# A change to a kernel

A Trainium2 kernel in raw Bass. Each change is traced through the code before it is run; then its result is given, and at the end why.

## The inputs

From the reference program:

~~~python
kernel_name = 'mk_adaln_d1_jaxref_r8_9bf67d'
~~~

The reference program's inputs, by name, type and shape:

~~~text
L0_attn_x: float32 [4, 256, 256]
L0_attn_Wq: float32 [256, 256]
L0_attn_bq: float32 [256]
L0_attn_Wk: float32 [256, 256]
L0_attn_bk: float32 [256]
L0_attn_Wv: float32 [256, 256]
L0_attn_bv: float32 [256]
L0_attn_Wo: float32 [256, 256]
L0_attn_bo: float32 [256]
L0_ffn_gate_kernel: float32 [256, 8]
L0_ffn_w0_kernel: float32 [8, 256, 512]
L0_ffn_w1_kernel: float32 [8, 256, 512]
L0_ffn_wo_kernel: float32 [8, 512, 256]
L0_c: float32 [4, 256]
L0_wmod: float32 [256, 1536]
~~~

## The kernel

This version passes the check below. Parts that the changes do not touch are left out, as marked.

~~~python
from contextlib import ExitStack
import concourse.bass as bass
from concourse import mybir
F32 = mybir.dt.float32
F32R = mybir.dt.float32r
BF16 = mybir.dt.bfloat16
I32 = mybir.dt.int32
U32 = mybir.dt.uint32
ALU = mybir.AluOpType
ACT = mybir.ActivationFunctionType
AX = mybir.AxisListType
P = 128
B, L, D = 4, 256, 256
HEADS, DH = 16, 16
NE, F = 8, 512
KC = D // P
QT = L // P
T = B * QT
NG = HEADS // 2
HR = 64
K_MAX = 3 * DH
K_SUB = K_MAX + 2
FC = F // P
NT = (2 * B * L + NE * (P - 1)) // P
TOK, E1, W2, DW = range(4)
EPS = 1e-5
def adaln_block(nc, x, wq, bq, wk, bk, wv, bv, wo, bo, gate, w0, w1, wout, cT, wmod, out):
    ctx = ExitStack()
    with ctx:
        top = [16512]
        def at(name, shape, dt, offset):
            return nc.alloc_sbuf_tensor_at(name, shape, dt, offset=offset)
        def sb(name, shape, dt):
            n = 4 if dt != BF16 else 2
            for s in shape[1:]:
                n *= s
            t = at(name, shape, dt, top[0])
            top[0] += (n + 31) // 32 * 32
            return t
        def sem(name):
            return ctx.enter_context(nc.semaphore(name))
# ... lines 42 to 81 left out
        on = at("on", [P, QT, D], F32, late + 20480)
        ohi = at("ohi", [P, KC, L], F32R, late + 22528)
        olo = at("olo", [P, KC, L], F32R, late + 24576)
        rden = sb("rden", [P, HEADS], F32)
        h2r = sb("h2r", [P, QT, D], F32)
        info = sb("info", [P, QT, 4], F32)
        pad_info = sb("pad_info", [P, 4], F32)
        h2T = sb("h2T", [P, KC, L], F32)
        iota8 = sb("iota8", [P, NE], F32)
        region = sb("region", [P, NE], F32)
        steps = sb("steps", [P, NE], F32)
        ones8 = sb("ones8", [P, NE], F32)
        tile_no = sb("tile_no", [P, NT], F32)
        tile_row = sb("tile_row", [P, NT], F32)
        token = sb("token", [P, T], F32)
        pad_row = sb("pad_row", [P, 1], F32)
        upper = sb("upper", [P, P], BF16)
        ones_bf = sb("ones_bf", [P, P], BF16)
        lg = sb("lg", [P, QT, NE], F32)
# ... lines 101 to 107 left out
        picked = sb("picked", [P, T, NE], BF16)
        pos = sb("pos", [P, QT, NE], F32)
        slotf = sb("slotf", [P, QT, 2], F32)
        slot = sb("slot", [P, QT, 2], U32)
        count = sb("count", [P, NE], F32)
        tiles = sb("tiles", [P, NE], F32)
        tend = sb("tend", [P, NE], F32)
# ... lines 115 to 117 left out
        pick = sb("pick", [P, NT, NE], F32)
        prod = sb("prod", [P, NT, NE], F32)
        texp = sb("texp", [P, NT], F32)
        tbase = sb("tbase", [P, NT], F32)
        tcount = sb("tcount", [P, NT], F32)
        trow = sb("trow", [P, NT], F32)
        valid = sb("valid", [P, NT], F32)
        gidx = sb("gidx", [P, NT], U32)
        texp_i = sb("texp_i", [P, NT], I32)
        gcur = [sb(f"gcur{i}", [P, 1], U32) for i in range(2)]
        ecur = [sb(f"ecur{i}", [P, 1], F32) for i in range(2)]
        tok = [sb(f"tok{i}", [P, 1], U32) for i in range(2)]
        wgt = [sb(f"wgt{i}", [P, 1], F32) for i in range(2)]
        wtmp = [sb(f"wtmp{i}", [P, 1], F32) for i in range(2)]
        tokg = [sb(f"tokg{i}", [P, 1], U32) for i in range(2)]
        inf = [sb(f"inf{i}", [P, 4], F32) for i in range(2)]
        xg = [sb(f"xg{i}", [P, D], F32) for i in range(2)]
        xT = [sb(f"xT{i}", [P, KC, P], F32) for i in range(2)]
        act0 = [sb(f"act0{i}", [P, F], F32) for i in range(2)]
        inter = [sb(f"inter{i}", [P, F], F32) for i in range(2)]
        iT = [sb(f"iT{i}", [P, FC, P], F32) for i in range(2)]
        ys = [sb(f"ys{i}", [P, D], F32) for i in range(2)]
        acc = sb("acc", [P, T, D], F32)
        assert top[0] <= nc.sbuf_usable_end, top[0]
        ps_s = [ctx.enter_context(nc.psum_tensor(f"ps_s{i}", [P, 2, L], F32)) for i in range(2)]
        ps_t = [ctx.enter_context(nc.psum_tensor(f"ps_t{i}", [P, 2, QT * L], F32)) for i in range(2)]
        ps_pv = ctx.enter_context(nc.psum_tensor("ps_pv", [P, 2, L], F32))
        ps_w = ctx.enter_context(nc.psum_tensor("ps_w", [P, 512], F32))
# ... lines 146 to 149 left out
        ps_x = ps_w[:, 0:KC * P].rearrange("p (k t) -> p k t", k=KC)
        ps_i = ps_pv[:].rearrange("p a b -> p (a b)")
        ps_y = [ps_s[i][:, 0, :] for i in range(2)]
        info_d = nc.dram_tensor("routed", (NE * B * L + P, 4), F32, kind="Internal").ap()
        h2_d = nc.dram_tensor("h2_rows", (B * L + P, D), F32, kind="Internal").ap()
        acc_d = nc.dram_tensor("mixture_sums", (B * L + P, D), F32, kind="Internal").ap()
        scratch = nc.dram_tensor("qk_scratch", (B, 4, D, L), F32, kind="Internal").ap()
        mod_d = nc.dram_tensor("mod_scratch", (4, B, D), F32, kind="Internal").ap()
# ... lines 158 to 206 left out
        wo_ps = sem("wo_ps")
# ... lines 208 to 212 left out
        pad_out = sem("pad_out")
# ... lines 214 to 224 left out
        slot_ok = sem("slot_ok")
        routed = sem("routed")
        count_ps = sem("count_ps")
        plan_ok = sem("plan_ok")
# ... lines 229 to 232 left out
        act0_ok = sem("act0_ok")
        inter_ok = sem("inter_ok")
        i_ps = sem("i_ps")
        cur_ok = sem("cur_ok")
        tokg_ok = sem("tokg_ok")
        inf_in = [sem(f"inf_in{i}") for i in range(2)]
        h2_out = sem("h2_out")
        zeros_out = sem("zeros_out")
        pool_waited = sem("pool_waited")
        tok_ok = sem("tok_ok")
        wtmp_ok = sem("wtmp_ok")
        pos_ok = sem("pos_ok")
        iT_ok = sem("iT_ok")
        y_ps = sem("y_ps")
        wgt_ok = sem("wgt_ok")
        ys_ok = sem("ys_ok")
# ... lines 249 to 252 left out
        def landed(b):
            return 64 * (b // 2 + 1)
        block = ctx.enter_context(nc.Block())
        @block.sync
        def _(sp):
            def rows(w):
                return w.rearrange("(k p) n -> p k n", p=P)
# ... lines 260 to 274 left out
            sp.dma_start(acc_d.rearrange("(t p) d -> p t d", p=P),
                         h2T[:, 0, :].unsqueeze(1).broadcast_to([P, T + 1, D])).then_inc(pad_out, 16)
            sp.dma_start(h2_d[B * L:B * L + P], h2T[:, 0, :]).then_inc(pad_out, 16)
            n = (NE * B * L + P) * 4 // P
            sp.dma_start(info_d.rearrange("(p r) c -> p (r c)", p=P),
                         h2T[:].rearrange("p k t -> p (k t)")[:, 0:n]).then_inc(zeros_out, 16)
            sp.wait_ge(zeros_out, 16)
            sp.dma_start(info_d[NE * B * L:NE * B * L + P], pad_info[:]).then_inc(pad_out, 16)
            sp.wait_ge(mrow_ok, 3)
            for i, (r, c) in ((GA, (32, 0)), (SBI, (32, D)), (CB1, (64, 0)), (GB, (64, D))):
                sp.dma_start(mod_d[i], mrow[r:r + B, c:c + D]).then_inc(mod_out, 16)
# ... lines 286 to 306 left out
            def maxima(b):
                p = b % 2
                sp.wait_ge(mhi_ok, b + 1)
                sp.wait_ge(mlo_ok, b + 1)
                for hp in range(2):
                    for i in range(2):
                        r = HR * hp + K_MAX + i
                        sp.dma_start(qs[r:r + 1, p, :, :].bitcast(F32),
                                     mneg[NG * hp:NG * hp + NG, i, :].bitcast(F32)).then_inc(m_in[p], 16)
            def experts(first, n):
                for e in range(first, first + n):
                    for i, w in enumerate((w0, w1)):
                        sp.dma_start(w01[:, e, :, F * i:F * i + F], rows(w[e])).then_inc(w01_in, 16)
# ... lines 320 to 329 left out
            for e in range(NE):
                sp.dma_start(wex[:, e], wout[e].rearrange("(m p) d -> p m d", p=P)).then_inc(wex_in, 16)
            sp.wait_ge(y_added[0], 16 * ((NT + 1) // 2))
            sp.wait_ge(y_added[1], 16 * (NT // 2))
            for b in range(B):
                sp.dma_start(acc[:, QT * b:QT * b + QT, :],
                             acc_d[L * b:L * b + L].rearrange("(t p) d -> p t d", p=P)).then_inc(acc_in[b], 16)
            for b in range(B):
                sp.wait_ge(res_ok, b + 1)
# ... lines 339 to 342 left out
        def _(pool):
            chain = [0]
            def link(ins):
                chain[0] += 1
                ins.then_inc(pool_chain, 1)
                pool.wait_ge(pool_chain, chain[0])
            link(nc.gpsimd.memset(ident[:], 0.0))
            nc.gpsimd.affine_select(out=ident[:], in_=ident[:], compare_op=ALU.not_equal, fill=1.0, base=0,
                                    pattern=[[-1, P]], channel_multiplier=1).then_inc(ident_ok, 1)
            link(nc.gpsimd.memset(mhalf[:], -0.5))
            nc.gpsimd.memset(va[:], 1.0).then_inc(ones_ok, 1)
            for p in range(2):
                nc.gpsimd.memset(ks[:, p].bitcast(F32), 1.0).then_inc(ones_ok, 1)
            for t, pattern, base, mult in ((iota8[:], [[1, NE]], 0, 0), (region[:], [[B * L, NE]], 0, 0),
                                           (steps[:], [[P, NE]], 0, 0), (tile_no[:], [[1, NT]], 0, 0),
                                           (tile_row[:], [[P, NT]], 0, 1), (token[:], [[P, T]], 0, 1),
                                           (pad_row[:], [[0, 1]], NE * B * L, 1)):
                nc.gpsimd.iota(t, pattern, base=base, channel_multiplier=mult, allow_small_or_imprecise_dtypes=True)
            link(nc.gpsimd.memset(upper[:], 1.0))
            nc.gpsimd.affine_select(out=upper[:], in_=upper[:], compare_op=ALU.is_gt, fill=0.0, base=0,
                                    pattern=[[1, P]], channel_multiplier=-1)
            nc.gpsimd.memset(ones8[:], 1.0)
            nc.gpsimd.memset(ones_bf[:], 1.0).then_inc(const_ok, 1)
            link(nc.gpsimd.memset(pad_info[:], 0.0))
            nc.gpsimd.iota(pad_info[:, TOK:TOK + 1], [[0, 1]], base=B * L, channel_multiplier=1,
                           allow_small_or_imprecise_dtypes=True).then_inc(pad_ok, 1)
            nc.gpsimd.memset(h2T[:], 0.0).then_inc(pad_ok, 1)
            def rsqrt(ln, b):
                pool.wait_ge(var_ok, B * ln + b + 1)
                s = slice(QT * b, QT * b + QT)
                nc.gpsimd.tensor_tensor(rstd[:, ln, s], veps[:, ln, s], mhalf[:], ALU.pow).then_inc(rstd_ok, 1)
            for b in range(B):
                rsqrt(0, b)
            pool.wait_ge(gates_in, 64)
            pool.wait_ge(small_in, 80)
            for b in range(B):
                link(nc.gpsimd.tensor_tensor(gbo[:], bo_b[:], gates[:, GA, b, :], ALU.mult))
                pool.wait_ge(h1n_ok, b + 1)
                for t in range(QT):
                    last = nc.gpsimd.tensor_tensor(xs[:, QT * b + t, :], xs[:, QT * b + t, :], gbo[:], ALU.add)
                    link(last)
                pool.sem_inc(xb_ok, 1)
            def modulate(b):
                rsqrt(1, b)
                pool.wait_ge(h2n_ok, b + 1)
                h = h2r[:]
                for i, op in ((CB1, ALU.mult), (SBI, ALU.add)):
                    g = gates[:, i, b, :].unsqueeze(1).broadcast_to([P, QT, D])
                    last = nc.gpsimd.tensor_tensor(h, h, g, op)
                    if op == ALU.mult:
                        link(last)
                last.then_inc(h2_ok, 1)
                pool.wait_ge(h2_ok, b + 1)
                pool.dma_start(h2_d[L * b:L * b + L].rearrange("(t p) d -> p t d", p=P), h).then_inc(h2_out, 16)
            def route(b):
                pool.wait_ge(slot_ok, b + 1)
                if b == 0:
                    pool.wait_ge(pad_out, 48)
                for t in range(QT):
                    for c in range(2):
                        nc.gpsimd.indirect_dma_start(
                            out=info_d, out_offset=bass.IndirectOffsetOnAxis(ap=slot[:, t, c:c + 1], axis=0),
                            in_=info[:, t, :], in_offset=None).then_inc(routed, 16)
            for b in range(B):
                modulate(b)
                route(b)
            def apart():
                pool.sem_inc(pool_waited, 1)
            def fetch(j, par):
                nc.gpsimd.tensor_copy(gcur[par][:], gidx[:, bass.ds(j, 1)]).then_inc(cur_ok, 1)
                nc.gpsimd.tensor_copy(ecur[par][:], texp[:, bass.ds(j, 1)]).then_inc(cur_ok, 1)
                pool.wait_ge(cur_ok, 2 * j + 2)
                apart()
                nc.gpsimd.indirect_dma_start(
                    out=inf[par][:], out_offset=None, in_=info_d,
                    in_offset=bass.IndirectOffsetOnAxis(ap=gcur[par][:], axis=0)).then_inc(inf_in[par], 16)
            def gather(i, par, wait=True):
                j = 2 * i + par
                pool.wait_ge(inf_in[par], 16 * i + 16)
                apart()
                nc.gpsimd.tensor_copy(tokg[par][:], inf[par][:, TOK:TOK + 1]).then_inc(tokg_ok, 1)
                pool.wait_ge(tokg_ok, j + 1)
                if wait:
                    pool.wait_ge(x_ps, j - 1)
                apart()
                nc.gpsimd.indirect_dma_start(
                    out=xg[par][:], out_offset=None, in_=h2_d,
                    in_offset=bass.IndirectOffsetOnAxis(ap=tokg[par][:], axis=0)).then_inc(xg_in[par], 16)
            def weigh(i, par):
                j = 2 * i + par
                g = inf[par]
                nc.gpsimd.tensor_copy(tok[par][:], g[:, TOK:TOK + 1]).then_inc(tok_ok, 1)
                nc.gpsimd.tensor_scalar(wtmp[par][:], g[:, E1:E1 + 1], ecur[par][:], g[:, DW:DW + 1],
                                        ALU.is_equal, ALU.mult).then_inc(wtmp_ok, 1)
                pool.wait_ge(wtmp_ok, j + 1)
                apart()
                nc.gpsimd.tensor_tensor(wgt[par][:], wtmp[par][:], g[:, W2:W2 + 1], ALU.add).then_inc(wgt_ok, 1)
            def add_rows(i, par):
                j = 2 * i + par
                pool.wait_ge(ys_ok, j + 3)
                pool.wait_ge(tok_ok, j + 1)
                if not isinstance(i, int) or i + par:
                    pool.wait_ge(y_added[1 - par], 16 * i + 16 * par)
                apart()
                nc.gpsimd.indirect_dma_start(
                    out=acc_d, out_offset=bass.IndirectOffsetOnAxis(ap=tok[par][:], axis=0),
                    in_=ys[par][:], in_offset=None, compute_op=ALU.add).then_inc(y_added[par], 16)
            pool.wait_ge(routed, 64 * B)
            pool.wait_ge(h2_out, 16 * B)
            pool.wait_ge(plan_ok, 1)
            fetch(0, 0)
            fetch(1, 1)
            gather(0, 0, wait=False)
            gather(0, 1, wait=False)
            weigh(0, 0)
            fetch(2, 0)
            n = (NT - 3) // 2
            def two_tiles(i):
                for par in range(2):
                    gather(i + 1, par)
                    add_rows(i, par)
                    weigh(i + par, 1 - par)
                    fetch(2 * i + par + 3, 1 - par)
            two_tiles(0)
            with pool.Fori(1, n) as i:
                two_tiles(i)
            gather(n + 1, 0)
            add_rows(n, 0)
            weigh(n, 1)
            add_rows(n, 1)
            weigh(n + 1, 0)
            add_rows(n + 1, 0)
        @block.scalar
        def _(act):
            act.wait_ge(c_in, 16)
            nc.scalar.activation(sc[:], cT_sb[:], ACT.Silu).then_inc(silu_ok, 1)
            def project(b):
                act.wait_ge(hT_ps, b + 1)
                act.wait_ge(modT_ok, 1)
                if b:
                    act.wait_ge(h_ok, b)
                for k in range(KC):
                    nc.scalar.activation(hT[:, k, :], ps_wk[:, k, :], ACT.Identity, scale=modT[:, 2 + k, b:b + 1],
                                         bias=modT[:, k, b:b + 1]).then_inc(hT_ok, 1)
                act.wait_ge(small_in, 80)
                for i, (done, ready) in enumerate(((q_ps, qhi_ok), (k_ps, khi_ok))):
                    act.wait_ge(done, b + 1)
                    if b:
                        act.wait_ge(qk_out[(b - 1) % 2], landed(b - 1))
                    for m in range(KC):
                        last = nc.scalar.activation(qk[:, 2 * i, m, :], ps_qk[i][:, m, :], ACT.Identity,
                                                    bias=bqk[:, i, m:m + 1])
                    last.then_inc(ready, 1)
            def maxima(b):
                act.wait_ge(mT_ps, b + 1)
                if b:
                    act.wait_ge(m_in[(b - 1) % 2], landed(b - 1))
                nc.scalar.activation(mneg[:, 0, :], ps_w[0:HEADS, 0:L], ACT.Copy, scale=-1.0).then_inc(mhi_ok, 1)
            def exponentials(b, g):
                u = NG * b + g
                act.wait_ge(t_ps, u + 1)
                if u >= 4:
                    act.wait_ge(pv_ps, u // 2 - 1)
                nc.scalar.activation(probs[:, g % 4], ps_t[g % 2][:], ACT.Exp, scale=1.0 / DH).then_inc(exp_ok, 1)
            def keep_o(b, half):
                act.wait_ge(pv_ps, 4 * b + 2 * half + 2)
                if b:
                    act.wait_ge(tr1_ps, QT * b)
                nc.scalar.activation(oT[:, 2 * half:2 * half + 2, :], ps_pv[:], ACT.Copy).then_inc(oT_ok, 1)
            def split_o(b):
                act.wait_ge(tr2_ps, b + 1)
                if b:
                    act.wait_ge(wo_ps, b)
                nc.scalar.activation(ohi[:], ps_wk, ACT.Copy).then_inc(ohi_ok, 1)
            def keep_h2T(b):
                act.wait_ge(h2T_ps, b + 1)
                if b:
                    act.wait_ge(lg_ps, b)
                else:
                    act.wait_ge(pad_out, 48)
                nc.scalar.activation(h2T[:], ps_wk, ACT.Copy).then_inc(h2T_ok, 1)
            def exp_gap(b):
                act.wait_ge(dlt_ok, b + 1)
                nc.scalar.activation(edlt[:], dlt[:], ACT.Exp).then_inc(edlt_ok, 1)
# ... lines 527 to 550 left out
            def keep_x(i, par):
                j = 2 * i + par
                act.wait_ge(x_ps, j + 1)
                nc.scalar.activation(xT[par][:], ps_x, ACT.Copy).then_inc(xT_ok, 1)
            def silu(i, par):
                j = 2 * i + par
                act.wait_ge(hid_ps, j + 1)
                act.wait_ge(inter_ok, j + 1)
                nc.scalar.activation(act0[par][:], ps_h[par][:, 0, :], ACT.Silu).then_inc(act0_ok, 1)
            def scale_y(i, par):
                j = 2 * i + par
                act.wait_ge(y_ps, j + 1)
                act.wait_ge(wgt_ok, j + 1)
                if not isinstance(i, int) or i:
                    act.wait_ge(y_added[par], 16 * i)
                nc.scalar.activation(ys[par][:], ps_y[par], ACT.Copy, scale=wgt[par][:]).then_inc(ys_ok, 1)
            act.sem_inc(ys_ok, 2)
            keep_x(0, 0)
            keep_x(0, 1)
            silu(0, 0)
            n = (NT - 3) // 2
            def two_tiles(i):
                for par in range(2):
                    silu(i + par, 1 - par)
                    scale_y(i, par)
                    keep_x(i + 1, par)
# ... lines 577 to 586 left out
        def _(dve):
            chain = [0]
            def link(ins):
                chain[0] += 1
                ins.then_inc(dve_chain, 1)
                dve.wait_ge(dve_chain, chain[0])
            def variance(ln, b):
                for t in range(QT):
                    link(nc.vector.bn_stats(stats[:, t, :], xs[:, QT * b + t, :]))
                    link(nc.vector.bn_aggr(mv[:, ln, QT * b + t, :], stats[:, t, :]))
                nc.vector.tensor_scalar(veps[:, ln, QT * b:QT * b + QT], mv[:, ln, QT * b:QT * b + QT, 1],
                                        EPS, None, ALU.add).then_inc(var_ok, 1)
            def normalise(b):
                dve.wait_ge(rstd_ok, b + 1)
                if b:
                    dve.wait_ge(hT_ps, b)
                for t in range(QT):
                    i = QT * b + t
                    last = nc.vector.tensor_scalar(h1n[:, t, :], xs[:, i, :], mv[:, 0, i, 0:1], rstd[:, 0, i:i + 1],
                                                   ALU.subtract, ALU.mult)
                last.then_inc(h1n_ok, 1)
# ... lines 608 to 630 left out
            def row_max(b, u):
                hp, qt, gg = u % 2, u // 8, u // 2 % 4
                dve.wait_ge(s_ps, 16 * b + u + 1)
                nc.vector.reduce_max(mx[:, b % 2, qt, NG * hp + 2 * gg:NG * hp + 2 * gg + 2], ps_s[hp][:],
                                     AX.X).then_inc(mx_ok, 1)
            def maxima(b):
                dve.wait_ge(mhi_ok, b + 1)
                nc.vector.scalar_tensor_tensor(out=mneg[:, 1, :], in0=ps_w[0:HEADS, 0:L], scalar=-1.0,
                                               in1=mneg[:, 0, :].bitcast(F32), op0=ALU.mult,
                                               op1=ALU.subtract).then_inc(mlo_ok, 1)
            def divide(b, qt):
                o = ps_w[:].rearrange("p (h c) -> p h c", h=HEADS)
                dve.wait_ge(tr1_ps, QT * b + qt + 1)
                link(nc.vector.reciprocal(rden[:], o[:, :, DH]))
                nc.vector.tensor_tensor(on[:, qt, :].rearrange("p (h d) -> p h d", h=HEADS), o[:, :, 0:DH],
                                        rden[:].unsqueeze(2).broadcast_to([P, HEADS, DH]),
                                        ALU.mult).then_inc(on_ok, 1)
            def split_o(b):
                dve.wait_ge(ohi_ok, b + 1)
                nc.vector.tensor_tensor(olo[:], ps_wk, ohi[:].bitcast(F32), ALU.subtract).then_inc(olo_ok, 1)
            def residual(b):
                dve.wait_ge(wo_ps, b + 1)
                dve.wait_ge(xb_ok, b + 1)
                ga = gates[:, GA, b, :].unsqueeze(1).broadcast_to([P, QT, D])
                link(nc.vector.tensor_tensor(on[:], ps_wk, ga, ALU.mult))
                s = xs[:, QT * b:QT * b + QT, :]
                nc.vector.tensor_tensor(s, on[:], s, ALU.add).then_inc(x2_ok, 1)
                dve.wait_ge(x2_ok, b + 1)
                variance(1, b)
            def normalise2(b):
                dve.wait_ge(rstd_ok, B + b + 1)
                if b:
                    dve.wait_ge(h2_out, 16 * b)
                    dve.wait_ge(h2T_ps, b)
                for t in range(QT):
                    i = QT * b + t
                    last = nc.vector.tensor_scalar(h2r[:, t, :], xs[:, i, :], mv[:, 1, i, 0:1], rstd[:, 1, i:i + 1],
                                                   ALU.subtract, ALU.mult)
                last.then_inc(h2n_ok, 1)
            def choose(b):
# ... lines 671 to 674 left out
                for t in range(QT):
                    link(nc.vector.max(m8[:, t, :], lg[:, t, :]))
                    link(nc.vector.max_index(i8[:, t, :], m8[:, t, :], lg[:, t, :]))
                nc.vector.tensor_tensor(dlt[:], m8[:, :, 1], m8[:, :, 0], ALU.subtract).then_inc(dlt_ok, 1)
                link(nc.vector.tensor_copy(e12[:], i8[:, :, 0:2]))
                for t in range(QT):
# ... lines 681 to 683 left out
                nc.vector.tensor_tensor(picked[:, QT * b:QT * b + QT, :], hot[:, :, 0, :], hot[:, :, 1, :],
                                        ALU.add).then_inc(picked_ok, 1)
            def weigh(b):
                dve.wait_ge(edlt_ok, b + 1)
                if b:
                    dve.wait_ge(routed, 64 * b)
                nc.vector.tensor_copy(info[:, :, TOK], token[:, QT * b:QT * b + QT])
                nc.vector.tensor_copy(info[:, :, E1], e12[:, :, 0])
                link(nc.vector.tensor_scalar(wsum[:], edlt[:], 1.0, None, ALU.add))
                link(nc.vector.reciprocal(wsum[:], wsum[:]))
                link(nc.vector.tensor_tensor(info[:, :, W2], edlt[:], wsum[:], ALU.mult))
                link(nc.vector.tensor_tensor(info[:, :, DW], wsum[:], info[:, :, W2], ALU.subtract))
            def place(b):
                dve.wait_ge(rank_ps, b + 1)
                nc.vector.tensor_tensor(pos[:], ps_w[:, 0:QT * NE].rearrange("p (t e) -> p t e", t=QT),
                                        region[:].unsqueeze(1).broadcast_to([P, QT, NE]), ALU.add).then_inc(pos_ok, 1)
                dve.wait_ge(pos_ok, b + 1)
                for t in range(QT):
                    link(nc.vector.tensor_tensor(hot[:, t], hot[:, t], pos[:, t, :].unsqueeze(1).broadcast_to([P, 2, NE]),
                                                 ALU.mult))
                link(nc.vector.tensor_reduce(slotf[:], hot[:], AX.X, ALU.add))
                nc.vector.tensor_copy(slot[:], slotf[:]).then_inc(slot_ok, 1)
            def plan():
                def per_tile(t):
                    return t[:].unsqueeze(2).broadcast_to([P, NT, NE])
                def per_expert(t, n=NT):
                    return t[:].unsqueeze(1).broadcast_to([P, n, NE])
                dve.wait_ge(count_ps, 1)
                link(nc.vector.tensor_copy(count[:], ps_w[:, 0:NE]))
                link(nc.vector.tensor_tensor(prod[:, 0:NE, :], count[:].unsqueeze(2).broadcast_to([P, NE, NE]),
                                             per_expert(steps, NE), ALU.is_gt))
                link(nc.vector.tensor_reduce(tiles[:], prod[:, 0:NE, :], AX.X, ALU.add))
                link(nc.vector.tensor_tensor_scan(tend[:], ones8[:], tiles[:], 0.0, ALU.mult, ALU.add))
                link(nc.vector.tensor_tensor(tbeg[:], tend[:], tiles[:], ALU.subtract))
                link(nc.vector.tensor_tensor(prod[:], per_expert(tend), per_tile(tile_no), ALU.is_le))
                link(nc.vector.tensor_reduce(texp[:], prod[:], AX.X, ALU.add))
                link(nc.vector.tensor_scalar(texp[:], texp[:], NE - 1.0, None, ALU.min))
                link(nc.vector.tensor_copy(texp_i[:], texp[:]))
                link(nc.vector.tensor_tensor(pick[:], per_expert(iota8), per_tile(texp), ALU.is_equal))
                link(nc.vector.tensor_tensor(prod[:], pick[:], per_expert(tbeg), ALU.mult))
                link(nc.vector.tensor_reduce(tbase[:], prod[:], AX.X, ALU.add))
                link(nc.vector.tensor_tensor(prod[:], pick[:], per_expert(count), ALU.mult))
                link(nc.vector.tensor_reduce(tcount[:], prod[:], AX.X, ALU.add))
                link(nc.vector.scalar_tensor_tensor(out=trow[:], in0=tbase[:], scalar=-float(P), in1=tile_row[:],
                                                    op0=ALU.mult, op1=ALU.add))
                link(nc.vector.tensor_tensor(valid[:], trow[:], tcount[:], ALU.is_lt))
                link(nc.vector.scalar_tensor_tensor(out=trow[:], in0=texp[:], scalar=float(B * L), in1=trow[:],
                                                    op0=ALU.mult, op1=ALU.add))
                link(nc.vector.scalar_tensor_tensor(out=trow[:], in0=trow[:], scalar=pad_row[:], in1=valid[:],
                                                    op0=ALU.subtract, op1=ALU.mult))
                nc.vector.tensor_scalar(gidx[:], trow[:], pad_row[:], None, ALU.add).then_inc(plan_ok, 1)
            dve.wait_ge(x_in[0], 16)
            variance(0, 0)
            dve.wait_ge(mod_ps, 1)
# ... lines 738 to 745 left out
            for r, c in ((32, 0), (64, D)):
# ... lines 747 to 750 left out
                nc.vector.scalar_tensor_tensor(out=g, in0=s, scalar=-1.0, in1=a, op0=ALU.add,
                                               op1=ALU.mult).then_inc(mrow_ok, 1)
            dve.wait_ge(modT_ps, 1)
            nc.vector.tensor_copy(modT[:, 0:2, :], ps_w[:, 0:2 * B].rearrange("p (j b) -> p j b", j=2))
            nc.vector.tensor_scalar(modT[:, 2:4, :], ps_w[:, 2 * B:4 * B].rearrange("p (j b) -> p j b", j=2),
                                    1.0, None, ALU.add).then_inc(modT_ok, 1)
            normalise(0)
            dve.wait_ge(wraw_in, 64)
            for s in (slice(0, 3), slice(3, 4)):
                link(nc.vector.tensor_copy(whi[:, s], w_raw[:, s]))
                nc.vector.tensor_tensor(wlo[:, s], w_raw[:, s], whi[:, s].bitcast(F32),
                                        ALU.subtract).then_inc(wsplit_ok, 1)
            project(0)
            for b in range(1, B):
# ... lines 765 to 806 left out
            weigh(B - 1)
            place(B - 1)
            plan()
            def gate_up(i, par):
                j = 2 * i + par
                dve.wait_ge(act0_ok, j + 1)
                nc.vector.tensor_tensor(inter[par][:], ps_h[par][:, 1, :], act0[par][:], ALU.mult).then_inc(inter_ok, 1)
            def keep_i(i, par):
                j = 2 * i + par
                dve.wait_ge(i_ps, j + 1)
                nc.vector.tensor_copy(iT[par][:].rearrange("p m t -> p (m t)"), ps_i).then_inc(iT_ok, 1)
# ... lines 818 to 825 left out
            for b in range(B):
                a = acc[:, QT * b:QT * b + QT, :]
                dve.wait_ge(acc_in[b], 16)
                link(nc.vector.tensor_tensor(a, a, gates[:, GB, b, :].unsqueeze(1).broadcast_to([P, QT, D]), ALU.mult))
                nc.vector.tensor_tensor(a, a, xs[:, QT * b:QT * b + QT, :], ALU.add).then_inc(res_ok, 1)
        @block.tensor
        def _(pe):
            w_reader = [None]
            def take_w():
                if w_reader[0]:
                    pe.wait_ge(*w_reader[0])
            def three(out, stat, mov, first, last):
                for i, (s, m) in enumerate(((stat[0], mov[0]), (stat[0], mov[1]), (stat[1], mov[0]))):
                    ins = nc.tensor.matmul(out, s, m, start=first and i == 0, stop=last and i == 2)
                return ins
# ... lines 841 to 868 left out
            def score(b, u):
                p, hp, qt, gg = b % 2, u % 2, u // 8, u // 2 % 4
                if u == 0:
                    pe.wait_ge(stack_in[p], 12 * 16 * (b // 2 + 1))
                if 16 * b + u >= 2:
                    pe.wait_ge(mx_ok, 16 * b + u - 1)
                r = HR * hp
                for i in range(2):
                    g = 2 * gg + i
                    last = nc.tensor.matmul(ps_s[hp][:, i, :], qs[r:r + K_MAX, p, g, P * qt:P * qt + P],
                                            ks[r:r + K_MAX, p, g, :], start=True, stop=True)
                last.then_inc(s_ps, 1)
            def maxima(b):
                pe.wait_ge(mx_ok, 16 * (b + 1))
                take_w()
                for qt in range(QT):
                    last = nc.tensor.transpose(ps_w[0:HEADS, P * qt:P * qt + P], mx[:, b % 2, qt, :], ident[:])
                last.then_inc(mT_ps, 1)
                w_reader[0] = (mlo_ok, b + 1)
# ... lines 888 to 903 left out
            def weighted(b, n):
                pe.wait_ge(exp_ok, NG * b + 2 * n + 2)
                if n % 2 == 0 and 4 * b + n:
                    pe.wait_ge(oT_ok, 2 * b + n // 2)
                for kc in range(QT):
                    for h in range(4 * n, 4 * n + 4):
                        r = 32 * (h % 4)
                        last = nc.tensor.matmul(ps_pv[r:r + 32, n % 2, :], va[:, b % 3, kc, h, :],
                                                probs[:, h // 2 % 4, h % 2, L * kc:L * kc + L],
                                                start=kc == 0, stop=kc == QT - 1)
                last.then_inc(pv_ps, 1)
            def o_rows(b, qt):
                pe.wait_ge(oT_ok, 2 * (b + 1))
                take_w()
                for n in range(HEADS // 4):
                    last = nc.tensor.transpose(ps_w[:, P * n:P * n + P], oT[:, n, P * qt:P * qt + P], ident[:])
                last.then_inc(tr1_ps, 1)
                w_reader[0] = (on_ok, QT * b + qt + 1)
            def o_columns(b):
                pe.wait_ge(on_ok, QT * (b + 1))
                take_w()
                for k in range(KC):
                    for qt in range(QT):
                        last = nc.tensor.transpose(ps_wk[:, k, P * qt:P * qt + P], on[:, qt, P * k:P * k + P], ident[:])
                last.then_inc(tr2_ps, 1)
                w_reader[0] = (olo_ok, b + 1)
            def project_o(b):
                pe.wait_ge(olo_ok, b + 1)
                take_w()
                pe.wait_ge(wsplit_ok, 2)
                for qt in range(QT):
                    for k in range(KC):
                        c = slice(P * qt, P * qt + P)
                        last = three(ps_wk[:, qt, :], (ohi[:, k, c], olo[:, k, c]),
                                     (whi[:, 3, k, :], wlo[:, 3, k, :]), k == 0, k == KC - 1)
                last.then_inc(wo_ps, 1)
                w_reader[0] = (x2_ok, b + 1)
            def h2_columns(b):
                pe.wait_ge(h2_ok, b + 1)
                take_w()
                for k in range(KC):
                    for t in range(QT):
                        last = nc.tensor.transpose(ps_wk[:, k, P * t:P * t + P], h2r[:, t, P * k:P * k + P], ident[:])
                last.then_inc(h2T_ps, 1)
                w_reader[0] = (h2T_ok, b + 1)
            def logits(b):
                take_w()
                for t in range(QT):
                    for k in range(KC):
                        last = nc.tensor.matmul(ps_w[:, NE * t:NE * t + NE], h2T[:, k, P * t:P * t + P],
                                                gate_sb[:, k, :], start=k == 0, stop=k == KC - 1)
                last.then_inc(lg_ps, 1)
                w_reader[0] = (lg_ok, b + 1)
            def ranks(b):
                pe.wait_ge(picked_ok, b + 1)
                pe.wait_ge(const_ok, 1)
                take_w()
                for t in range(QT):
                    i = QT * b + t
                    for n in range(i + 1):
                        last = nc.tensor.matmul(ps_w[:, NE * t:NE * t + NE], upper[:] if n == i else ones_bf[:],
                                                picked[:, n, :], start=n == 0, stop=n == i)
                last.then_inc(rank_ps, 1)
                w_reader[0] = (pos_ok, b + 1)
# ... lines 968 to 1026 left out
            def columns_x(i, par):
                j = 2 * i + par
                pe.wait_ge(xg_in[par], 16 * i + 16)
                pe.wait_ge(xT_ok, j)
                for k in range(KC):
                    last = nc.tensor.transpose(ps_x[:, k, :], xg[par][:, P * k:P * k + P], ident[:])
                last.then_inc(x_ps, 1)
            def expert(i, par):
                return pe.value_load(texp_i[0:1, bass.ds(2 * i + par, 1)], min_val=0, max_val=NE - 1)
            def hidden(i, par):
                j = 2 * i + par
                e = expert(i, par)
                pe.wait_ge(xT_ok, j + 1)
                pe.wait_ge(inter_ok, j + 1)
                for n in range(2):
                    for k in range(KC):
                        last = nc.tensor.matmul(ps_h[par][:, n, :], xT[par][:, k, :],
                                                w01[:, bass.ds(e, 1), k, F * n:F * n + F],
                                                start=k == 0, stop=k == KC - 1)
                last.then_inc(hid_ps, 1)
            def columns_i(i, par):
                j = 2 * i + par
                pe.wait_ge(inter_ok, j + 3)
                pe.wait_ge(iT_ok, j + 1)
                for m in range(FC):
                    last = nc.tensor.transpose(ps_i[:, P * m:P * m + P], inter[par][:, P * m:P * m + P], ident[:])
                last.then_inc(i_ps, 1)
            def down(i, par):
                j = 2 * i + par
                e = expert(i, par)
                pe.wait_ge(iT_ok, j + 2)
                pe.wait_ge(ys_ok, j + 1)
                for m in range(FC):
                    last = nc.tensor.matmul(ps_y[par], iT[par][:, m, :], wex[:, bass.ds(e, 1), m, :],
                                            start=m == 0, stop=m == FC - 1)
                last.then_inc(y_ps, 1)
# ... lines 1063 to 1085 left out
def kernel(**inputs):
# ... lines 1087 to 1098 left out
    for n in names:
        a = np.ascontiguousarray(given[n])
        arrays[n] = a
        args.append(nc.dram_tensor(n, a.shape, mybir.dt.from_np(a.dtype), kind="ExternalInput").ap())
    out = nc.dram_tensor("out", (B, L, D), F32, kind="ExternalOutput").ap()
# ... lines 1104 to 1107 left out
~~~

## The check

Each version is built for the chip and then run in the instruction-level simulator with its race detector on. The run must end, and the outputs must be finite and agree with the reference within bounds. A version can fail by a data race, a semaphore race, a deadlock, NaN or inf, wrong values, a read of memory that it has not written, or a refusal by the build. The simulator fills memory that was never written with NaN and refuses most reads of bytes that still belong to an earlier tile. The race detector takes semaphore waits and drains, with what follows from them, as order. Queue order serves between TensorE's matmuls and transposes, except in the row-tile case below; on another engine it does not order a compute instruction's write after an earlier compute instruction's read, whatever the distance. It also counts as data races, when nothing orders them, two engines on one PSUM bank and 32-partition quadrant, reads included; two matmuls from different row tiles of one tiling mode into one bank and quadrant; and two Pool instructions in which different Q7 cores both read or both write the same 16 partitions, the cores being counted from each operand's start partition. A wait on an engine's compute instruction covers its earlier compute instructions. Most reads of SBUF or PSUM bytes last written under another tensor's name are refused, padding included.

## Change 1, to the kernel above

~~~diff
--- before.py
+++ after.py
@@ -22,6 +22,7 @@
 K_SUB = K_MAX + 2
 FC = F // P
 NT = (2 * B * L + NE * (P - 1)) // P
+NB = NE * B * L // P + 1
 TOK, E1, W2, DW = range(4)
 EPS = 1e-5
 def adaln_block(nc, x, wq, bq, wk, bk, wv, bv, wo, bo, gate, w0, w1, wout, cT, wmod, out):
@@ -85,16 +86,15 @@
         rden = sb("rden", [P, HEADS], F32)
         h2r = sb("h2r", [P, QT, D], F32)
         info = sb("info", [P, QT, 4], F32)
-        pad_info = sb("pad_info", [P, 4], F32)
+        pad_info = sb("pad_info", [P, NB, 4], F32)
         h2T = sb("h2T", [P, KC, L], F32)
         iota8 = sb("iota8", [P, NE], F32)
         region = sb("region", [P, NE], F32)
         steps = sb("steps", [P, NE], F32)
         ones8 = sb("ones8", [P, NE], F32)
         tile_no = sb("tile_no", [P, NT], F32)
-        tile_row = sb("tile_row", [P, NT], F32)
+        block_expert = sb("block_expert", [P, NB], F32)
         token = sb("token", [P, T], F32)
-        pad_row = sb("pad_row", [P, 1], F32)
         upper = sb("upper", [P, P], BF16)
         ones_bf = sb("ones_bf", [P, P], BF16)
         lg = sb("lg", [P, QT, NE], F32)
@@ -108,6 +108,9 @@
         picked = sb("picked", [P, T, NE], BF16)
         pos = sb("pos", [P, QT, NE], F32)
         slotf = sb("slotf", [P, QT, 2], F32)
+        slot_n = sb("slot_n", [P, QT, 2], U32)
+        slot_b = sb("slot_b", [P, QT, 2], U32)
+        slot_p = sb("slot_p", [P, QT, 2], U32)
         slot = sb("slot", [P, QT, 2], U32)
         count = sb("count", [P, NE], F32)
         tiles = sb("tiles", [P, NE], F32)
@@ -119,18 +122,14 @@
         prod = sb("prod", [P, NT, NE], F32)
         texp = sb("texp", [P, NT], F32)
         tbase = sb("tbase", [P, NT], F32)
-        tcount = sb("tcount", [P, NT], F32)
-        trow = sb("trow", [P, NT], F32)
-        valid = sb("valid", [P, NT], F32)
-        gidx = sb("gidx", [P, NT], U32)
+        tblock = sb("tblock", [P, NT], F32)
+        tblock_i = sb("tblock_i", [P, NT], I32)
         texp_i = sb("texp_i", [P, NT], I32)
-        gcur = [sb(f"gcur{i}", [P, 1], U32) for i in range(2)]
-        ecur = [sb(f"ecur{i}", [P, 1], F32) for i in range(2)]
-        tok = [sb(f"tok{i}", [P, 1], U32) for i in range(2)]
-        wgt = [sb(f"wgt{i}", [P, 1], F32) for i in range(2)]
-        wtmp = [sb(f"wtmp{i}", [P, 1], F32) for i in range(2)]
+        entries = sb("entries", [P, NB, 4], F32)
+        tok = sb("tok", [P, NB], U32)
+        wgt = sb("wgt", [P, NB], F32)
         tokg = [sb(f"tokg{i}", [P, 1], U32) for i in range(2)]
-        inf = [sb(f"inf{i}", [P, 4], F32) for i in range(2)]
+        toka = [sb(f"toka{i}", [P, 1], U32) for i in range(2)]
         xg = [sb(f"xg{i}", [P, D], F32) for i in range(2)]
         xT = [sb(f"xT{i}", [P, KC, P], F32) for i in range(2)]
         act0 = [sb(f"act0{i}", [P, F], F32) for i in range(2)]
@@ -150,7 +149,7 @@
         ps_x = ps_w[:, 0:KC * P].rearrange("p (k t) -> p k t", k=KC)
         ps_i = ps_pv[:].rearrange("p a b -> p (a b)")
         ps_y = [ps_s[i][:, 0, :] for i in range(2)]
-        info_d = nc.dram_tensor("routed", (NE * B * L + P, 4), F32, kind="Internal").ap()
+        info_d = nc.dram_tensor("routed", (P * NB, 4), F32, kind="Internal").ap()
         h2_d = nc.dram_tensor("h2_rows", (B * L + P, D), F32, kind="Internal").ap()
         acc_d = nc.dram_tensor("mixture_sums", (B * L + P, D), F32, kind="Internal").ap()
         scratch = nc.dram_tensor("qk_scratch", (B, 4, D, L), F32, kind="Internal").ap()
@@ -233,14 +232,12 @@
         act0_ok = sem("act0_ok")
         inter_ok = sem("inter_ok")
         i_ps = sem("i_ps")
-        cur_ok = sem("cur_ok")
         tokg_ok = sem("tokg_ok")
-        inf_in = [sem(f"inf_in{i}") for i in range(2)]
+        toka_ok = sem("toka_ok")
+        entries_in = sem("entries_in")
         h2_out = sem("h2_out")
-        zeros_out = sem("zeros_out")
         pool_waited = sem("pool_waited")
         tok_ok = sem("tok_ok")
-        wtmp_ok = sem("wtmp_ok")
         pos_ok = sem("pos_ok")
         iT_ok = sem("iT_ok")
         y_ps = sem("y_ps")
@@ -275,11 +272,7 @@
             sp.dma_start(acc_d.rearrange("(t p) d -> p t d", p=P),
                          h2T[:, 0, :].unsqueeze(1).broadcast_to([P, T + 1, D])).then_inc(pad_out, 16)
             sp.dma_start(h2_d[B * L:B * L + P], h2T[:, 0, :]).then_inc(pad_out, 16)
-            n = (NE * B * L + P) * 4 // P
-            sp.dma_start(info_d.rearrange("(p r) c -> p (r c)", p=P),
-                         h2T[:].rearrange("p k t -> p (k t)")[:, 0:n]).then_inc(zeros_out, 16)
-            sp.wait_ge(zeros_out, 16)
-            sp.dma_start(info_d[NE * B * L:NE * B * L + P], pad_info[:]).then_inc(pad_out, 16)
+            sp.dma_start(info_d.rearrange("(p r) c -> p r c", p=P), pad_info[:]).then_inc(pad_out, 16)
             sp.wait_ge(mrow_ok, 3)
             for i, (r, c) in ((GA, (32, 0)), (SBI, (32, D)), (CB1, (64, 0)), (GB, (64, D))):
                 sp.dma_start(mod_d[i], mrow[r:r + B, c:c + D]).then_inc(mod_out, 16)
@@ -355,16 +348,17 @@
                 nc.gpsimd.memset(ks[:, p].bitcast(F32), 1.0).then_inc(ones_ok, 1)
             for t, pattern, base, mult in ((iota8[:], [[1, NE]], 0, 0), (region[:], [[B * L, NE]], 0, 0),
                                            (steps[:], [[P, NE]], 0, 0), (tile_no[:], [[1, NT]], 0, 0),
-                                           (tile_row[:], [[P, NT]], 0, 1), (token[:], [[P, T]], 0, 1),
-                                           (pad_row[:], [[0, 1]], NE * B * L, 1)):
+                                           (token[:], [[P, T]], 0, 1),
+                                           (block_expert[:, 0:NB - 1], [[1, NE], [0, T]], 0, 0)):
                 nc.gpsimd.iota(t, pattern, base=base, channel_multiplier=mult, allow_small_or_imprecise_dtypes=True)
             link(nc.gpsimd.memset(upper[:], 1.0))
             nc.gpsimd.affine_select(out=upper[:], in_=upper[:], compare_op=ALU.is_gt, fill=0.0, base=0,
                                     pattern=[[1, P]], channel_multiplier=-1)
+            nc.gpsimd.memset(block_expert[:, NB - 1:NB], -1.0)
             nc.gpsimd.memset(ones8[:], 1.0)
             nc.gpsimd.memset(ones_bf[:], 1.0).then_inc(const_ok, 1)
             link(nc.gpsimd.memset(pad_info[:], 0.0))
-            nc.gpsimd.iota(pad_info[:, TOK:TOK + 1], [[0, 1]], base=B * L, channel_multiplier=1,
+            nc.gpsimd.iota(pad_info[:, :, TOK], [[0, NB]], base=B * L, channel_multiplier=1,
                            allow_small_or_imprecise_dtypes=True).then_inc(pad_ok, 1)
             nc.gpsimd.memset(h2T[:], 0.0).then_inc(pad_ok, 1)
             def rsqrt(ln, b):
@@ -408,19 +402,10 @@
                 route(b)
             def apart():
                 pool.sem_inc(pool_waited, 1)
-            def fetch(j, par):
-                nc.gpsimd.tensor_copy(gcur[par][:], gidx[:, bass.ds(j, 1)]).then_inc(cur_ok, 1)
-                nc.gpsimd.tensor_copy(ecur[par][:], texp[:, bass.ds(j, 1)]).then_inc(cur_ok, 1)
-                pool.wait_ge(cur_ok, 2 * j + 2)
-                apart()
-                nc.gpsimd.indirect_dma_start(
-                    out=inf[par][:], out_offset=None, in_=info_d,
-                    in_offset=bass.IndirectOffsetOnAxis(ap=gcur[par][:], axis=0)).then_inc(inf_in[par], 16)
             def gather(i, par, wait=True):
                 j = 2 * i + par
-                pool.wait_ge(inf_in[par], 16 * i + 16)
-                apart()
-                nc.gpsimd.tensor_copy(tokg[par][:], inf[par][:, TOK:TOK + 1]).then_inc(tokg_ok, 1)
+                blk = pool.value_load(tblock_i[0:1, bass.ds(j, 1)], min_val=0, max_val=NB - 1)
+                nc.gpsimd.tensor_copy(tokg[par][:], tok[:, bass.ds(blk, 1)]).then_inc(tokg_ok, 1)
                 pool.wait_ge(tokg_ok, j + 1)
                 if wait:
                     pool.wait_ge(x_ps, j - 1)
@@ -428,50 +413,43 @@
                 nc.gpsimd.indirect_dma_start(
                     out=xg[par][:], out_offset=None, in_=h2_d,
                     in_offset=bass.IndirectOffsetOnAxis(ap=tokg[par][:], axis=0)).then_inc(xg_in[par], 16)
-            def weigh(i, par):
-                j = 2 * i + par
-                g = inf[par]
-                nc.gpsimd.tensor_copy(tok[par][:], g[:, TOK:TOK + 1]).then_inc(tok_ok, 1)
-                nc.gpsimd.tensor_scalar(wtmp[par][:], g[:, E1:E1 + 1], ecur[par][:], g[:, DW:DW + 1],
-                                        ALU.is_equal, ALU.mult).then_inc(wtmp_ok, 1)
-                pool.wait_ge(wtmp_ok, j + 1)
-                apart()
-                nc.gpsimd.tensor_tensor(wgt[par][:], wtmp[par][:], g[:, W2:W2 + 1], ALU.add).then_inc(wgt_ok, 1)
             def add_rows(i, par):
                 j = 2 * i + par
-                pool.wait_ge(ys_ok, j + 3)
-                pool.wait_ge(tok_ok, j + 1)
+                blk = pool.value_load(tblock_i[0:1, bass.ds(j, 1)], min_val=0, max_val=NB - 1)
                 if not isinstance(i, int) or i + par:
                     pool.wait_ge(y_added[1 - par], 16 * i + 16 * par)
+                    apart()
+                nc.gpsimd.tensor_copy(toka[par][:], tok[:, bass.ds(blk, 1)]).then_inc(toka_ok, 1)
+                pool.wait_ge(toka_ok, j + 1)
+                pool.wait_ge(ys_ok, j + 3)
                 apart()
                 nc.gpsimd.indirect_dma_start(
-                    out=acc_d, out_offset=bass.IndirectOffsetOnAxis(ap=tok[par][:], axis=0),
+                    out=acc_d, out_offset=bass.IndirectOffsetOnAxis(ap=toka[par][:], axis=0),
                     in_=ys[par][:], in_offset=None, compute_op=ALU.add).then_inc(y_added[par], 16)
             pool.wait_ge(routed, 64 * B)
+            pool.wait_ge(wo_ps, B)
+            pool.dma_start(entries[:], info_d.rearrange("(p r) c -> p r c", p=P)).then_inc(entries_in, 16)
             pool.wait_ge(h2_out, 16 * B)
             pool.wait_ge(plan_ok, 1)
-            fetch(0, 0)
-            fetch(1, 1)
+            pool.wait_ge(tok_ok, 1)
             gather(0, 0, wait=False)
             gather(0, 1, wait=False)
-            weigh(0, 0)
-            fetch(2, 0)
+            gather(1, 0)
             n = (NT - 3) // 2
             def two_tiles(i):
-                for par in range(2):
-                    gather(i + 1, par)
-                    add_rows(i, par)
-                    weigh(i + par, 1 - par)
-                    fetch(2 * i + par + 3, 1 - par)
+                gather(i + 1, 1)
+                add_rows(i, 0)
+                gather(i + 2, 0)
+                add_rows(i, 1)
             two_tiles(0)
-            with pool.Fori(1, n) as i:
+            with pool.Fori(1, n - 1) as i:
                 two_tiles(i)
+            gather(n, 1)
+            add_rows(n - 1, 0)
             gather(n + 1, 0)
-            add_rows(n, 0)
-            weigh(n, 1)
-            add_rows(n, 1)
-            weigh(n + 1, 0)
-            add_rows(n + 1, 0)
+            add_rows(n - 1, 1)
+            for j in range(2 * n, NT):
+                add_rows(j // 2, j % 2)
         @block.scalar
         def _(act):
             act.wait_ge(c_in, 16)
@@ -559,12 +537,14 @@
                 nc.scalar.activation(act0[par][:], ps_h[par][:, 0, :], ACT.Silu).then_inc(act0_ok, 1)
             def scale_y(i, par):
                 j = 2 * i + par
+                blk = act.value_load(tblock_i[0:1, bass.ds(j, 1)], min_val=0, max_val=NB - 1)
                 act.wait_ge(y_ps, j + 1)
-                act.wait_ge(wgt_ok, j + 1)
                 if not isinstance(i, int) or i:
                     act.wait_ge(y_added[par], 16 * i)
-                nc.scalar.activation(ys[par][:], ps_y[par], ACT.Copy, scale=wgt[par][:]).then_inc(ys_ok, 1)
+                nc.scalar.activation(ys[par][:], ps_y[par], ACT.Copy, scale=wgt[:, bass.ds(blk, 1)]).then_inc(ys_ok, 1)
             act.sem_inc(ys_ok, 2)
+            act.wait_ge(plan_ok, 1)
+            act.wait_ge(wgt_ok, 1)
             keep_x(0, 0)
             keep_x(0, 1)
             silu(0, 0)
@@ -702,7 +682,11 @@
                     link(nc.vector.tensor_tensor(hot[:, t], hot[:, t], pos[:, t, :].unsqueeze(1).broadcast_to([P, 2, NE]),
                                                  ALU.mult))
                 link(nc.vector.tensor_reduce(slotf[:], hot[:], AX.X, ALU.add))
-                nc.vector.tensor_copy(slot[:], slotf[:]).then_inc(slot_ok, 1)
+                link(nc.vector.tensor_copy(slot_n[:], slotf[:]))
+                link(nc.vector.tensor_scalar(slot_b[:], slot_n[:], 7, None, ALU.logical_shift_right))
+                link(nc.vector.tensor_scalar(slot_p[:], slot_n[:], P - 1, None, ALU.bitwise_and))
+                nc.vector.scalar_tensor_tensor(out=slot[:], in0=slot_p[:], scalar=float(NB), in1=slot_b[:],
+                                               op0=ALU.mult, op1=ALU.add).then_inc(slot_ok, 1)
             def plan():
                 def per_tile(t):
                     return t[:].unsqueeze(2).broadcast_to([P, NT, NE])
@@ -722,16 +706,16 @@
                 link(nc.vector.tensor_tensor(pick[:], per_expert(iota8), per_tile(texp), ALU.is_equal))
                 link(nc.vector.tensor_tensor(prod[:], pick[:], per_expert(tbeg), ALU.mult))
                 link(nc.vector.tensor_reduce(tbase[:], prod[:], AX.X, ALU.add))
-                link(nc.vector.tensor_tensor(prod[:], pick[:], per_expert(count), ALU.mult))
-                link(nc.vector.tensor_reduce(tcount[:], prod[:], AX.X, ALU.add))
-                link(nc.vector.scalar_tensor_tensor(out=trow[:], in0=tbase[:], scalar=-float(P), in1=tile_row[:],
+                link(nc.vector.tensor_tensor(tblock[:], tile_no[:], tbase[:], ALU.subtract))
+                link(nc.vector.scalar_tensor_tensor(out=tblock[:], in0=texp[:], scalar=float(T), in1=tblock[:],
                                                     op0=ALU.mult, op1=ALU.add))
-                link(nc.vector.tensor_tensor(valid[:], trow[:], tcount[:], ALU.is_lt))
-                link(nc.vector.scalar_tensor_tensor(out=trow[:], in0=texp[:], scalar=float(B * L), in1=trow[:],
-                                                    op0=ALU.mult, op1=ALU.add))
-                link(nc.vector.scalar_tensor_tensor(out=trow[:], in0=trow[:], scalar=pad_row[:], in1=valid[:],
-                                                    op0=ALU.subtract, op1=ALU.mult))
-                nc.vector.tensor_scalar(gidx[:], trow[:], pad_row[:], None, ALU.add).then_inc(plan_ok, 1)
+                nc.vector.tensor_scalar(tblock_i[:], tblock[:], NB - 1.0, None, ALU.min).then_inc(plan_ok, 1)
+            def weigh_all():
+                dve.wait_ge(entries_in, 16)
+                nc.vector.tensor_copy(tok[:], entries[:, :, TOK]).then_inc(tok_ok, 1)
+                link(nc.vector.tensor_tensor(wgt[:], entries[:, :, E1], block_expert[:], ALU.is_equal))
+                link(nc.vector.tensor_tensor(wgt[:], wgt[:], entries[:, :, DW], ALU.mult))
+                nc.vector.tensor_tensor(wgt[:], wgt[:], entries[:, :, W2], ALU.add).then_inc(wgt_ok, 1)
             dve.wait_ge(x_in[0], 16)
             variance(0, 0)
             dve.wait_ge(mod_ps, 1)
@@ -807,6 +791,7 @@
             weigh(B - 1)
             place(B - 1)
             plan()
+            weigh_all()
             def gate_up(i, par):
                 j = 2 * i + par
                 dve.wait_ge(act0_ok, j + 1)
~~~

### Trace

1. Hunks in order.
- `NB = NE*B*L//P + 1` = 65.
- `pad_info` becomes [P,65,4]; `block_expert` [P,65] replaces `tile_row` and `pad_row`.
- New `slot_n`, `slot_b`, `slot_p`, U32 [P,2,2].
- New `tblock`, `tblock_i`, `entries` [P,65,4], `tok` and `wgt` [P,65], `toka[2]`; `gidx`, `gcur`, `ecur`, `inf`, `wtmp` go.
- `info_d` becomes (P*NB,4) = 8320 rows, the same count as 8192+128.
- Semaphores: `toka_ok`, `entries_in` added; `cur_ok`, `inf_in`, `zeros_out`, `wtmp_ok` removed.
- SP: one DMA `pad_info` to `info_d` replaces two.
- Pool: iota and memset of `block_expert`, iota of `pad_info[:, :, TOK]`.
- Pool: `fetch` and `weigh` removed; `gather` and `add_rows` use `value_load(tblock_i)`; `entries` load; new loop order.
- ACT `scale_y`: `value_load`, scale from `wgt[:, ds(blk,1)]`; waits on `plan_ok`, `wgt_ok`.
- DVE `place`: slot permuted; `plan` ends in `tblock_i`; new `weigh_all`.

2. SBUF tensor sizes per partition. `pad_info` +1024, `block_expert` 288, slots 96, `tblock` pair 192, `entries` 1056, `tok` and `wgt` 576, `toka` 64: 3296 B. Removed: five 96 B tensors (480), `pad_row` 32, six pairs of 32 B tensors (384): 896 B. The tensor sizes sum to a net of about +2.4 KB. The total cannot be formed, since lines 42 to 81 and others are left out.

3. `pad_out`. Three increments of 16 remain (`acc_d`, `h2_d`, `info_d`), so 48 still means all three landed. `route(0)` waits for 48 before scattering into `info_d`. The SP wait on `pad_ok` lies in left-out lines; the writers of `pad_info` still increment it as before. The removed `zeros_out` wait ordered two DMAs that are now one.

4. Slot map. Slot s = e*1024 + rank, at most 8191. Row = (s & 127)*65 + (s >> 7). s=0 gives 0; s=1157 gives p=5, block 9, row 334; s=8191 gives 127*65+63 = 8318 < 8320. The map is one-to-one, and `(p r) c -> p r c` puts row p*65+r at `entries[p, r]`. The shift and the mask run U32 to U32 as single ops; values stay below 2^24 for the fp32 multiply-add. The three producers are linked. The rewrite of `slot` follows `dve.wait_ge(routed, 64 * b)` in `weigh(b)`, which precedes `place(b)` in the printed last batch.

5. Blocks and weights. NT = (2048+1016)//128 = 23, T = 8. `tblock = texp*8 + (j - tbeg[texp])`, capped at 64. `block_expert` is `[[1,8],[0,8]]`: 0 eight times, up to 7, then -1. Could a spare tile repeat a real block? A spare tile has texp 7 and j - tbeg7 ≥ tiles7, so its block lies past expert 7's filled blocks or is 64. Such entries hold token 1024+p, E1=W2=DW=0, so weight 0; `wgt` = (0==e)*0 + 0 even for expert 0. Rows 1024..1151 exist in `h2_d` and `acc_d`, and are distinct per partition. For real rows: E1==e gives DW+W2 = wsum, else W2, matching the removed Pool code.

6. `block_expert` writers: iota on columns 0..63 and memset on column 64, disjoint, both before the `const_ok` increment. PE waits `const_ok` in `ranks`, DVE waits `rank_ps` in `place`, so `weigh_all` reads after both.

7. `entries`. The Pool DMA follows `routed ≥ 256`, the total of 4 batches × 4 scatters × 16, and `pad_out ≥ 48` earlier on the same queue. DVE waits `entries_in`. The `tok` copy and the first `wgt` op only share reads. No cycle: `routed` needs `place(B-1)`, which precedes `weigh_all`. `tok_ok` and `wgt_ok` are now raised once and waited at 1.

8. `value_load` of `tblock_i`: Pool and ACT both wait `plan_ok ≥ 1` first; it is written once.

9. Pool loop, n = 10. Tile order of gathers: g0, g1, g2; then i=0: g3, a0, g4, a1; i=8: g19, a16, g20, a17; tail g21, a18, g22, a19, a20, a21, a22. 23 of each, in ascending j, so `tokg_ok` and `toka_ok` reach j+1 as waited. Deadlock? g(j) needs `x_ps ≥ j-1`, that is `columns_x(j-2)`. g3 needs columns_x(1), which needs g1 and `keep_x(0,0)`. g4 needs columns_x(2), after g2 and keep_x(1). In general g(2i+3) needs columns_x(2i+1), which needs xT_ok ≥ 2i+1; ACT's keep_x(2i) follows scale_y(2i-2), which needs a(2i-4), issued well before. g(2i+4) needs keep_x(2i+1), after scale_y(2i-1), needing a(2i-3), also issued. Gathers come earlier than before relative to adds, and need nothing not yet issued. The PE order is left out.

10. `toka[par]` rewrite in a(j) against the scatter a(j-2) that reads it as offsets. The copy follows `pool.wait_ge(y_added[1 - par], 16*i + 16*par)`. j=2: `y_added[1] ≥ 16`, a1 complete. a1 was issued after `y_added[0] ≥ 16`, a0 complete, on the same queue. So a(j-2) is covered. j=22: i=11, `y_added[1] ≥ 176`, a21 done, and a21 had waited `y_added[0] ≥ 176`, a20 done. The same chain serialises the accumulates into `acc_d`.

11. `tokg[par]` rewrite in g(j) against the gather DMA g(j-2), which reads `tokg[par]` as offsets and signals `xg_in[par]`. The code order is: `value_load`, `tensor_copy(tokg[par]...)`, wait `tokg_ok`, and only then `wait_ge(x_ps, j - 1)`. The wait that implies g(j-2) finished comes after the copy. In the old order the copy in g2 followed waits too: does anything cover it now? Before the copy in g2, Pool has waited on `routed`, `wo_ps`, `h2_out`, `plan_ok`, `tok_ok`, `tokg_ok ≥ 1`, `tokg_ok ≥ 2`. `tokg_ok ≥ 2` is the copy of g1, a Pool instruction later than the DMA g0 in the queue.

12. Does that order it? In the passing version the copy in g2 followed `inf_in[0] ≥ 32`, the completion of `fetch(2,0)`, a later DMA on the same queue, plus `cur_ok`, `wtmp_ok`; it likewise had no `xg_in` or `x_ps` wait. So some order was accepted there. Two readings: a later Pool instruction's completion covers the earlier offsets read (descriptors are generated on the Q7 cores, and "a wait on an engine's compute instruction covers its earlier compute instructions"), or a later same-queue DMA's completion covers it. The Trainium skill, "DMA: Bandwidth & Descriptors", states that within one queue of one SDMA engine, once a later descriptor completes, an earlier one has finished reading. The removed `inf_in` wait supplied the second order; it is gone. Under the first, `tokg_ok ≥ 2` closes g2, and `tokg_ok ≥ j` closes every g(j). A DMA's accesses are signalled by its own semaphore, and the Trainium skill does not say when the offsets are read.

13. Checking the old chain further: `fetch(2,0)` rewrote `gcur[0]` only after `inf_in[0] ≥ 16`, and `tok[par]` was rewritten after `y_added`. The old `tokg[0]` write in g2 had only the later-DMA wait and the instruction waits. In the new code, between DMA g0 and the copy of g2 no DMA semaphore is waited at all. For g3, the prior `x_ps ≥ 1` covers g0 only, not g1.

14. ACT `scale_y`: a register-offset scale into fp32 SBUF, read after `wgt_ok`; the builder's acceptance is not shown.

15. Weighing. Values, counts and cycles close. The open access is the Pool write of `tokg[0]` in `gather(1, 0)` against the offsets read of `gather(0, 0)`, with no DMA completion between them; it occurs on every run and before any ACT tile work. Behind it rank a build refusal for space or the dynamic scale. The forecast is a data race on `tokg`.

Verdict before the run: it fails with a data race (chance of passing: 40 in 100).

### Result

The version failed with a data race.

~~~text
RaceCondition: Single-core race (core 0)
WRITE(tokg0_132) without proper synchronization with prior op READ(tokg0_132) that updates xg_in0 to 16, but this WRITE only waited on xg_in0 >= 0.
Prior Instruction I-514 :  PL DMACopy out=[dt.float32@xg0_136_set:[[256, 128], [1, 256]]] in=[dt.float32@h2_rows_set:[[256, 1152], [1, 256]], dt.uint32@tokg0_132_set:[[1, 128], [1, 1]], R[Pool_last_index_512]] queue=qPoolDynamic mode=Copy oob_is_err=True cce_op=AluOpType.bypass single_packet=False ant_dge_precooked=False  update:S[xg_in0]+=16
Current Instruction I-543 :  PL TensorCopy out=[dt.uint32@tokg0_132_set:[[1, 128], [1, 1]]] in=[dt.uint32@tok_130_set:R[Pool_tmp_546][[65, 128], [1, 1]]]  update:S[tokg_ok]++1
~~~

## Trying a fix

Steps 11 and 15 found it: I-514 is the DMA of `gather(0, 0)`, reading `tokg0` and raising `xg_in0` to 16; I-543 is the copy in `gather(1, 0)`, ordered behind `xg_in0 >= 0` only. The `x_ps` wait must precede every such copy.

~~~diff
--- before.py
+++ after.py
@@ -406,8 +406,9 @@
                 j = 2 * i + par
                 blk = pool.value_load(tblock_i[0:1, bass.ds(j, 1)], min_val=0, max_val=NB - 1)
+                if wait:
+                    pool.wait_ge(x_ps, j - 1)
+                    apart()
                 nc.gpsimd.tensor_copy(tokg[par][:], tok[:, bass.ds(blk, 1)]).then_inc(tokg_ok, 1)
                 pool.wait_ge(tokg_ok, j + 1)
-                if wait:
-                    pool.wait_ge(x_ps, j - 1)
                 apart()
                 nc.gpsimd.indirect_dma_start(
~~~

`x_ps >= j - 1` means `columns_x` of tile j-2 has ended, after its wait on `xg_in[par]`, so the gather that read `tokg[par]` is complete. The first two gathers write fresh tiles. The DMA waits for the same counts as before, so no new deadlock arises, and `toka` is already ordered by `y_added`. What remains is a fault hidden behind the first, perhaps in the register-offset scale or the loop's left-out counterpart on PE. A pass is likely. Chance of passing: 82 in 100.

The patched version passed the check.

The pass confirms that waiting before the copy closes the race, and the new order in `gather` does not deadlock in the simulator; the patched version was not run on a chip. The patch cures the fault and gives up only the overlap of the `tokg` copy with the `x_ps` wait. "must precede every such copy" is too strong: the two `wait=False` copies need no wait, and a wait on `xg_in[par]` would order the rest too.

## Why change 1 failed

The deciding rule comes from the message: the read of an indirect DMA's offsets counts as open until a wait or an explicit drain implies that it has ended, and a later Pool compute instruction's `tokg_ok` does not supply that. The DMA's own completion does. So, likely, does the completion of a later DMA whose packets follow in the same rings. Before change 1 the copy followed `inf_in[0] ≥ 32`, the completion of the later `fetch(2, 0)`, which likely protected it. Whether a chip would gather wrong rows is unsettled.

The trace in hindsight. Steps 11 and 13 decided it, and they hold. The result settles step 12's two readings: `tokg_ok ≥ 2` does not cover the offsets read. The patched version differs only in `gather`, which settles the space doubt of step 2 and the register-offset scale of step 14 for the build and the simulator. Step 3 (`pad_ok` wait), step 4 (the order of `weigh` and `place` in the batches before the last) and step 9 (PE order) rested on left-out lines; the pass bears them out for this check. Step 12's account of the old protection remains likely, since no run tested it alone.

To carry over. When a change removes DMA-completion waits from a Pool loop that double-buffers the offsets of an indirect DMA, check that each rewrite of the offsets buffer follows a wait or an explicit drain that implies the earlier DMA's own completion. A wait placed after the rewrite, or on a later Pool compute instruction alone, does not satisfy the race detector.
